# A change to a kernel

A Trainium2 kernel in raw Bass. Each change is traced through the code before it is run; then its result is given, and at the end why.

## The inputs

The reference program's inputs, by name, type and shape:

~~~text
x: float32 [32, 128, 512]
ctx_512: float32 [32, 128, 128]
g_xattn: float32 [1]
g_ffn: float32 [1]
L0_ffn_Wr: float32 [512, 7]
L0_ffn_br: float32 [7]
L0_ffn_gate_bias: float32 [7]
L0_ffn_Wup: float32 [7, 512, 512]
L0_ffn_bup: float32 [7, 512]
L0_ffn_Wgate: float32 [7, 512, 512]
L0_ffn_bgate: float32 [7, 512]
L0_ffn_Wdown: float32 [7, 512, 512]
L0_ffn_bdown: float32 [7, 512]
L0_ffn_Wsu: float32 [512, 512]
L0_ffn_bsu: float32 [512]
L0_ffn_Wsg: float32 [512, 512]
L0_ffn_bsg: float32 [512]
L0_ffn_Wsd: float32 [512, 512]
L0_ffn_bsd: float32 [512]
~~~

## The kernel

This version passes the check below. Parts that the changes do not touch are left out, as marked.

~~~python
import concourse.bass as bass
from concourse import mybir
from contextlib import ExitStack
import numpy as np
F32 = mybir.dt.float32
F16 = mybir.dt.float16
I32 = mybir.dt.int32
ALU = mybir.AluOpType
ACT = mybir.ActivationFunctionType
AX = mybir.AxisListType
P = 128
NB = 32
HID = 512
KT = HID // P
CTX = 128
NH = 32
NKV = 8
D = HID // NH
UNITS = 4
HPU = NH // UNITS
BLK = NH // 2
E_R = 7
E_ALL = 8
TT = 256
EPS = 1e-5
WS = 64.0
BIG = 3.0e38
SLOT_TILES = NB * P * 2 // TT + E_R - 1
SH_TILES = NB * P // TT
SH_A = SH_TILES // 2
N_TILES = SLOT_TILES + SH_TILES
SH_B0 = SH_A + SLOT_TILES
R_COLS = SLOT_TILES * TT // P
EARLY = NB * SH_A // SH_TILES
SB = 4
XC = 8
ROOTS = (0, 1)
def need(eng, sem, value):
    if isinstance(value, int) and value <= 0:
        return
    eng.wait_ge(sem, value)
def program(nc, a, out):
    ctx = ExitStack()
    phase = ExitStack()
    with ctx:
        def sb(name, shape, dt, where=ctx):
            return where.enter_context(nc.sbuf_tensor(name, shape, dt))
        def sem(name):
            return ctx.enter_context(nc.semaphore(name))
        wsc = nc.dram_tensor("wsc", (E_ALL * KT, 3, P, 2 * HID), F16, kind="Internal").ap()
        xnd = nc.dram_tensor("xnd", (NB * P, 2 * HID), F16, kind="Internal").ap()
        idd = nc.dram_tensor("idd", (R_COLS * P, 1), F32, kind="Internal").ap()
        ysl = nc.dram_tensor("ysl", (SH_B0 * TT, HID), F32, kind="Internal").ap()
        X = sb("X", [P, NB, HID], F32)
        id16 = sb("id16", [P, P], F16)
        id32 = sb("id32", [P, P], F32)
        tri = sb("tri", [P, P], F16)
        one16 = sb("one16", [P, P], F16)
        gts = sb("gts", [P, 2], F32)
        tg = sb("tg", [P, 2], F32)
        st1 = sb("st1", [P, NB, 6], F32)
        mv1 = sb("mv1", [P, NB, 2], F32)
        ln = sb("ln", [P, 6, NB], F32)
        ln2 = sb("ln2", [P, 6, NB], F32)
        st2 = sb("st2", [P, NB, 6], F32)
        mv2 = sb("mv2", [P, NB, 2], F32)
        eps = sb("eps", [P, 1], F32)
        wr32 = sb("wr32", [P, KT, E_R], F32)
        wrs = sb("wrs", [P, 2, KT, E_R], F16)
        brb = sb("brb", [P, E_R], F32)
        gbb = sb("gbb", [P, E_R], F32)
        idx = sb("idx", [P, R_COLS], I32)
        pos = sb("pos", [P, NB, 2], I32)
        prb = sb("prb", [P, 2, NB], F32)
        etab = sb("etab", [P, N_TILES], I32)
        chg = sb("chg", [P, N_TILES], I32)
        tok = sb("tok", [P, NB], F32)
        idr = sb("idr", [R_COLS, P], F32)
        rpos = sb("rpos", [P, NB, 2], I32)
        sct = sb("sct", [P, 2, SB, 2], I32)
        stk = sb("stk", [P, 2, SB], F32)
        def sa(name, shape, dt):
            return sb(name, shape, dt, phase)
        C = sa("C", [P, NB, NKV * D], F32)
        xn32 = sa("xn32", [P, 2, HID], F32)
        qcat = sa("qcat", [P, 2, NH, 4, D], F16)
        kcat = sa("kcat", [P, 4, NKV, 2, 4, D], F16)
        qT = sa("qT", [P, 2, BLK, P], F16)
        kT = sa("kT", [P, 2, NKV, P], F16)
        negm = sa("negm", [P, 2, 2, BLK // 2], F16)
        negT = sa("negT", [BLK, 2, P], F16)
        Pt = sa("Pt", [P, 2, HPU, P], F32)
        Ps = sa("Ps", [P, 2, 2, HPU, P], F16)
        rec = sa("rec", [P, 2, NH // 2], F32)
        att = sa("att", [P, 2, HID], F32)
        wst = sa("wst", [P, 2, 3, HID], F32)
        whl = sa("whl", [P, 2, 3, 2, HID], F16)
        x2n = sa("x2n", [P, 4, HID], F32)
        xhl = sa("xhl", [P, 4, 2, HID], F16)
        xhT = sa("xhT", [P, 2, 2 * KT, P], F16)
        gate = sa("gate", [P, NB, 8], F32)
        bia = sa("bia", [P, NB, 8], F32)
        oh = sa("oh", [P, 2, NB, 8], F32)
        r1 = sa("r1", [P, NB, 8], F32)
        r2 = sa("r2", [P, NB, 8], F32)
        r3 = sa("r3", [P, NB, 8], F32)
        msum = sa("msum", [P, NB, 8], F16)
        mx = sa("mx", [P, NB], F32)
        rev8 = sa("rev8", [P, 8], F32)
        sel = sa("sel", [P, 2, NB], F32)
        ex = sa("ex", [P, 2, NB], F32)
        e8 = sa("e8", [P, 6, 8], F32)
        i8 = sa("i8", [P, 2, 8], I32)
        it = sa("it", [P, SLOT_TILES], F32)
        ef = sa("ef", [P, 2, SLOT_TILES], F32)
        phase.close()
        wb = sb("wb", [P, 2, 3, KT, 2, HID], F16)
        bb = sb("bb", [P, 2, 2, KT], F32)
        bd = sb("bd", [P, 2, HID], F32)
        xs = sb("xs", [P, 2, 2, 2 * HID], F16)
        xT = sb("xT", [P, 2, 2, KT, TT], F16)
        u32 = sb("u32", [P, 2, KT, TT], F32)
        uhl = sb("uhl", [P, 2, KT, TT], F16)
        sl = sb("sl", [P, KT, TT], F32)
        g32 = sb("g32", [P, KT, TT], F32)
        ghl = sb("ghl", [P, 2, KT, TT], F16)
        ixr = sb("ixr", [P, 2, 2], I32)
        ixf = sb("ixf", [P, 4, 2], I32)
        yb = sb("yb", [P, 2, 2, HID], F32)
        yg = sb("yg", [P, 4, 2, HID], F32)
        ys = sb("ys", [P, 2, HID], F32)
        ob = sb("ob", [P, 4, HID], F32)
        PS = [ctx.enter_context(nc.psum_tensor(f"PS{i}", [P, 2, 512], F32)) for i in range(4)]
        S = {}
        for n in ("const_in wr_in id0 id_ready ones_ready vone tanh_done tg_free var1 std1 ln1_ready chain chainp "
                  "xn_ready kh_ready qh_ready k_split v_ready q_split tk_done tq0_done tq1_done kT_ready qT0_ready qT1_ready "
                  "plo_g plo_v m_done max_done negx_done negT_ready t_done exp_done pv_done att_ready x1_ready rec_done st2_ready "
                  "w64_ready whi_ready wlo_ready "
                  "var2 std2 ln2_ready x2n_ready x2h_ready x2l_ready t2_done x2T_ready gate_done wrs_ready wrh_ready "
                  "rt_mask rt_cnt rt_sel rt_exp rt_pos rt_etab idz id_scat id_load idT idx_ready phaseC "
                  "xt_done xTa_ready xTv_ready l1_done l2_done l3_done u_ready uh_ready ul_ready s_ready g_ready gh_ready gl_ready y_ready "
                  "ix_ready sct_ready cx").split():
            S[n] = sem(n)
        neg_in = [sem(f"neg_in{j}") for j in range(2)]
        x_in = [sem(f"x_in{c}") for c in range(XC)]
        c_in = [sem(f"c_in{c}") for c in range(2)]
        w_in = [sem(f"w_in{j}") for j in range(2)]
        w_out = [sem(f"w_out{j}") for j in range(2)]
        x2_out = [sem(f"x2_out{j}") for j in range(4)]
        wl_in = [[sem(f"wl_in{l}{j}") for j in range(2)] for l in range(3)]
        bi_in = [sem(f"bi_in{j}") for j in range(2)]
        xs_in = [sem(f"xs_in{j}") for j in range(2)]
        xg_in = [sem(f"xg_in{j}") for j in range(2)]
        y_out = [sem(f"y_out{j}") for j in range(2)]
        scat = [sem(f"scat{j}") for j in range(2)]
        yg_in = [sem(f"yg_in{j}") for j in range(4)]
        ys_in = [sem(f"ys_in{j}") for j in range(2)]
        cmb = [sem(f"cmb{j}") for j in range(4)]
        o_out = [sem(f"o_out{j}") for j in range(4)]
        block = ctx.enter_context(nc.Block())
        Mb, Tb = PS[0], PS[1]
        Rb = PS[2]
        Ob = PS[3]
        Rb16 = [Rb[:, j, :].bitcast(F16).rearrange("p (n c) -> p n c", c=P) for j in range(2)]
        Obv = [Ob[:, j, 0:(NH // 2) * (D + 1)].rearrange("p (h c) -> p h c", c=D + 1) for j in range(2)]
        NT = [Ob[0:BLK, j, 384:384 + P // 2].bitcast(F16) for j in range(2)]
        LG = PS[0][:, 0, 0:NB * 8].rearrange("p (b e) -> p b e", e=8)
        def over_batches(eng, body):
            body(0, 0, 0)
            body(0, 1, 1)
            with eng.Fori(0, (NB - 4) // 4) as i:
                for k in range(4):
                    body(2 * i + 1 + k // 2, k % 2, (k + 2) % 4)
            body(NB // 2 - 1, 0, NB % 4 + 2)
            body(NB // 2 - 1, 1, NB % 4 + 3)
        def follow(half, par, quad, n):
            b = par + n
            if isinstance(half, int) and 2 * half + b >= NB:
                return None
            return half + b // 2, b % 2, (quad + n) % 4
        def number(half, par):
            return 2 * half + par
        def loads(half):
            if isinstance(half, int):
                return min(max(1, half - SH_A // 2 + 2), SLOT_TILES // 2 + 2)
            return half - SH_A // 2 + 2
        def tokens(half, shared=None):
            if shared is None:
                shared = not SH_A // 2 <= half < SH_B0 // 2
            if not shared:
                return xg_in, 32 * (half - SH_A // 2 + 1)
            late = isinstance(half, int) and half < SH_A // 2 or shared == "early"
            return xs_in, 32 * (half + 1 if late else half - SLOT_TILES // 2 + 1)
        def over_tiles(tile):
            first, second = SH_A // 2, SH_B0 // 2
            peeled = [0], [first - 1], [second - 1, second], [N_TILES // 2 - 1]
            loops = [(lambda h: 1, lambda h: tokens(h, "early")), (loads, lambda h: tokens(h, False)),
                     (lambda h: loads(N_TILES), lambda h: tokens(h, "late"))]
            for n, halves in enumerate(peeled):
                for half in halves:
                    for par in range(2):
                        tile(half, par, loads, tokens)
                if n < 3:
                    yield halves[-1] + 1, peeled[n + 1][0], *loops[n]
        @block.sync
        def _(sp):
            def load_w(b, par):
                sp.dma_start(wst[:, par, :, :], a["wall"][b]).then_inc(w_in[par], 16)
            xv = a["x"].rearrange("b p d -> p b d")
            n = NB // XC
            for c in range(XC):
                sp.dma_start(X[:, c * n:(c + 1) * n, :], xv[:, c * n:(c + 1) * n, :]).then_inc(x_in[c], 16)
                if c < 2:
                    cs = slice(0, n) if c == 0 else slice(n, NB)
                    sp.dma_start(C[:, cs, :], a["ctx"].rearrange("b t d -> t b d")[:, cs, :]).then_inc(c_in[c], 16)
                if c == 0:
                    load_w(0, 0)
                    load_w(1, 1)
                    sp.dma_start(gts[:, 0:1], a["g_xattn"].unsqueeze(0).to_broadcast([P, 1])).then_inc(S["const_in"], 16)
                    sp.dma_start(gts[:, 1:2], a["g_ffn"].unsqueeze(0).to_broadcast([P, 1])).then_inc(S["const_in"], 16)
                    sp.dma_start(brb[:, :], a["br"].unsqueeze(0).to_broadcast([P, E_R])).then_inc(S["const_in"], 16)
                    sp.dma_start(gbb[:, :], a["gbias"].unsqueeze(0).to_broadcast([P, E_R])).then_inc(S["const_in"], 16)
                    sp.dma_start(wr32[:, :, :], a["wr"].rearrange("(k p) e -> p k e", p=P)).then_inc(S["wr_in"], 16)
            def neg_rows(half, par, pair):
                sp.wait_ge(S["negT_ready"], 2 * number(half, par) + pair + 1)
                sp.dma_start(qT[3 * D::64, par, BLK // 2 * pair:BLK // 2 * (pair + 1), :],
                             negT[:, pair, :]).then_inc(neg_in[pair], 16)
            def store_w(half, par, last):
                b = number(half, par)
                sp.wait_ge(S["wlo_ready"], b + 1)
                sp.dma_start(wsc[bass.ds(b, 1)].rearrange("o l p r -> (o p) l r"),
                             whl[:, par, :, :, :].rearrange("p l h c -> p l (h c)")).then_inc(w_out[par], 16)
                if not last:
                    load_w(b + 2, par)
            neg_rows(0, 0, 0)
            def body(half, par, quad):
                nx = follow(half, par, quad, 1)
                neg_rows(half, par, 1)
                if not (isinstance(half, int) and number(half, par) == 0):
                    pv = (half - 1, 1) if par == 0 else (half, 0)
                    store_w(*pv, nx is None)
                if nx is not None:
                    neg_rows(*nx[:2], 0)
# ... lines 244 to 254 left out
            def expert(i):
                return sp.value_load(etab[0:1, bass.ds(i, 1)], min_val=0, max_val=E_ALL - 1)
            def other(i):
                return {"cond": sp.value_load(chg[0:1, bass.ds(i, 1)], min_val=0, max_val=1)}
            def load_layer(l, e, par, cond):
                sp.dma_start(wb[:, par, l, :, :, :].rearrange("p k h c -> p k (h c)"),
                             wsc.rearrange("(e k) l p r -> e l p k r", k=KT)[bass.ds(e, 1), l].rearrange("o p k r -> (o p) k r"), **cond).then_inc(wl_in[l][par], 16)
            def load_bias(e, par, cond):
                sp.dma_start(bb[:, par, :, :].rearrange("p l k -> p (l k)"),
                             a["bcol"][bass.ds(e, 1)].rearrange("o p r -> (o p) r"), **cond).then_inc(bi_in[par], 16)
                sp.dma_start(bd[:, par, :], a["bdown"][bass.ds(e, 1), :].to_broadcast([P, HID]), **cond).then_inc(bi_in[par], 16)
            def store_y(i, par):
                sp.wait_ge(S["y_ready"], 2 * i + 2)
                sp.dma_start(ysl[bass.ds(i * TT, TT), :].rearrange("(t p) c -> p t c", p=P), yb[:, par, :, :]).then_inc(y_out[par], 16)
            def load_x(i, par, b):
                need(sp, S["xt_done"], 2 * i - 2)
                for t in range(2):
                    sp.dma_start(xs[:, par, t, :], xnd[bass.ds((b + t) * P, P), :]).then_inc(xs_in[par], 16)
# ... lines 273 to 300 left out
            def yes(i):
                return always
# ... lines 303 to 312 left out
            def early_rows(n):
                for k in range(2):
                    need(sp, cmb[k], n)
                    sp.dma_start(ys[:, k, :], ysl[bass.ds((2 * n + k) * P, P), :]).then_inc(ys_in[k], 16)
            def puts(n):
                for slot in range(4):
                    sp.wait_ge(cmb[slot], n + 1)
                    b = 2 * n + slot % 2 + (EARLY if slot >= 2 else 0)
                    sp.dma_start(out[bass.ds(b, 1)].rearrange("o p c -> (o p) c"), ob[:, slot, :]).then_inc(o_out[slot], 16)
# ... lines 322 to 324 left out
            def late(j, par, more):
                if more:
                    load_x(SH_B0 + j + 2, par, EARLY + 2 * j + 4)
                puts(j - 1)
                early_rows(j)
# ... lines 330 to 338 left out
        def _(g):
            cp = [0]
            def link(ins):
                cp[0] += 1
                ins.then_inc(S["chainp"], 1)
                g.wait_ge(S["chainp"], cp[0])
# ... lines 345 to 349 left out
            g.wait_ge(S["id_ready"], 2)
            g.tensor_copy(id16[:, :], id32[:, :]).then_inc(S["id_ready"], 1)
            g.affine_select(out=tri[:, :], in_=one16[:, :], compare_op=ALU.is_gt, fill=0.0, base=0,
                            pattern=[[1, P]], channel_multiplier=-1).then_inc(S["id_ready"], 1)
# ... lines 354 to 367 left out
            def split_kq(half, par, quad):
                b = 2 * half + par
                g.wait_ge(S["kh_ready"], b + 1)
                cv = C[:, bass.ds(b, 1), :].rearrange("p o (h d) -> p (o h) d", d=D)
                g.tensor_tensor(kcat[:, quad, :, :, 1, :], cv.unsqueeze(2).to_broadcast([P, NKV, 2, D]),
                                kcat[:, quad, :, :, 0, :], ALU.subtract).then_inc(S["k_split"], 1)
                g.wait_ge(S["qh_ready"], b + 1)
                g.wait_ge(S["xn_ready"], b + 1)
                g.tensor_tensor(qcat[:, par, :, 0, :], xn32[:, par, :].rearrange("p (h d) -> p h d", d=D),
                                qcat[:, par, :, 1, :], ALU.subtract).then_inc(S["q_split"], 1)
            def low_p(half, par, u):
                g.wait_ge(S["exp_done"], 2 * (UNITS * (2 * half + par) + u + 1))
                g.tensor_tensor(Ps[:, u % 2, 1, :, :], Pt[:, u % 2, :, :], Ps[:, u % 2, 0, :, :], ALU.subtract).then_inc(S["plo_g"], 1)
            def residual(half, par):
                b = 2 * half + par
                g.wait_ge(S["att_ready"], 2 * b + 2)
                xv = X[:, bass.ds(b, 1), :].rearrange("p o c -> p (o c)")
                g.tensor_tensor(xv, xv, att[:, par, :], ALU.add).then_inc(S["x1_ready"], 1)
            def weights_lo(half, par):
                b = 2 * half + par
                g.wait_ge(S["whi_ready"], b + 1)
                g.tensor_tensor(whl[:, par, :, 1, :], wst[:, par, :, :], whl[:, par, :, 0, :], ALU.subtract).then_inc(S["wlo_ready"], 1)
# ... lines 390 to 393 left out
            def body(half, par, quad):
                if not (isinstance(half, int) and number(half, par) == 0):
                    residual(*((half - 1, 1) if par == 0 else (half, 0)))
                low_p(half, par, 1)
                after = follow(half, par, quad, 2)
                if after is not None:
                    split_kq(*after)
                low_p(half, par, 3)
                weights_lo(half, par)
            over_batches(g, body)
            residual(NB // 2 - 1, 1)
            def low2(i):
                for k in range(4):
                    g.wait_ge(S["x2n_ready"], 4 * i + k + 1)
                    g.wait_ge(S["x2h_ready"], 4 * i + k + 1)
                    g.tensor_tensor(xhl[:, k, 1, :], x2n[:, k, :], xhl[:, k, 0, :], ALU.subtract).then_inc(S["x2l_ready"], 1)
# ... lines 410 to 437 left out
            def gather(i, par):
                g.wait_ge(S["xt_done"], 2 * i - 2)
                g.nop(nofuse=True)
                g.tensor_copy(ixr[:, par, :], idx[:, bass.ds(2 * (i - SH_A), 2)]).then_inc(S["ix_ready"], 1)
                g.wait_ge(S["ix_ready"], i - SH_A + 1)
                g.nop(nofuse=True)
                for t in range(2):
                    g.indirect_dma_start(out=xs[:, par, t, :], out_offset=None, in_=xnd,
                                         in_offset=bass.IndirectOffsetOnAxis(ap=ixr[:, par, t:t + 1], axis=0)).then_inc(xg_in[par], 16)
# ... lines 447 to 451 left out
            def fetch(n):
                for slot in range(4):
                    b = 2 * n + slot % 2 + (EARLY if slot >= 2 else 0)
                    if not isinstance(n, int):
                        g.wait_ge(cmb[slot], n)
                        g.nop(nofuse=True)
# ... lines 458 to 467 left out
        def _(act):
# ... lines 469 to 471 left out
            def root1(n, bs):
                act.wait_ge(S["var1"], n)
                act.activation(ln[:, 2, bs], mv1[:, bs, 1], ACT.Sqrt, bias=eps[:, 0:1]).then_inc(S["std1"], 1)
# ... lines 475 to 479 left out
            def high(half, par, quad):
                b = 2 * half + par
                need(act, S["pv_done"], UNITS * (b - 3))
                cv = C[:, bass.ds(b, 1), :].rearrange("p o (h d) -> p (o h) d", d=D)
                for dup in range(2):
                    ins = act.activation(kcat[:, quad, :, dup, 0:3:2, :], cv.unsqueeze(2).to_broadcast([P, NKV, 2, D]), ACT.Copy)
                ins.then_inc(S["kh_ready"], 1)
                need(act, S["tq1_done"], b - 1)
                act.activation(qcat[:, par, :, 1:3, :], X[:, bass.ds(b, 1), :].rearrange("p o (h d) -> p (o h) d", d=D).unsqueeze(2).to_broadcast([P, NH, 2, D]),
                               ACT.Identity, bias=ln[:, 1, bass.ds(b, 1)], scale=ln[:, 0, bass.ds(b, 1)]).then_inc(S["qh_ready"], 1)
            def evac_q0(half, par):
                b = 2 * half + par
                act.wait_ge(S["tq0_done"], b + 1)
                act.activation(qT[:, par, 0:8, :], Rb16[1], ACT.Copy).then_inc(S["qT0_ready"], 1)
            def exps(half, par, u):
                n = UNITS * (2 * half + par) + u
                need(act, S["pv_done"], n - 1)
                for odd in range(2):
                    act.wait_ge(S["t_done"], 2 * n + odd + 1)
                    heads = slice(odd * 4, odd * 4 + 4)
                    act.activation(Ps[:, u % 2, 0, heads, :].rearrange("p h s -> p (h s)"), Tb[:, odd, :], ACT.Exp, scale=float(D) ** -0.5)
                    act.activation(Pt[:, u % 2, heads, :].rearrange("p h s -> p (h s)"), Tb[:, odd, :], ACT.Exp, scale=float(D) ** -0.5).then_inc(S["exp_done"], 1)
            def weights_hi(half, par):
                b = 2 * half + par
                act.wait_ge(S["w64_ready"], b + 1)
                if not (isinstance(b, int) and b < 2):
                    act.wait_ge(w_out[par], 16 * half)
                act.activation(whl[:, par, :, 0, :], wst[:, par, :, :], ACT.Copy).then_inc(S["whi_ready"], 1)
# ... lines 508 to 510 left out
            def body(half, par, quad):
# ... lines 512 to 516 left out
                exps(half, par, 1)
                if isinstance(half, int) and (half, par) == ROOTS:
                    root1(2, slice(NB // XC, NB))
                    act.wait_ge(S["ln1_ready"], 2)
# ... lines 521 to 530 left out
            def norm2(i, first):
                for k in range(4):
                    b = 4 * i + k
                    if not first:
                        act.wait_ge(S["t2_done"], b - 3)
                        act.wait_ge(x2_out[k], 16 * i)
                    act.activation(xhl[:, k, 0, :], X[:, bass.ds(b, 1), :].rearrange("p o c -> p (o c)"),
                                   ACT.Identity, bias=ln2[:, 1, bass.ds(b, 1)], scale=ln2[:, 0, bass.ds(b, 1)]).then_inc(S["x2h_ready"], 1)
# ... lines 539 to 544 left out
            def evac_x(i, par):
                act.wait_ge(S["xt_done"], 2 * i + 1)
                need(act, S["l1_done"], 2 * i - 2)
                act.activation(xT[:, par, :, :, 0:P], PS[3][:, 0, :].bitcast(F16).rearrange("p (h k c) -> p h k c", h=2, k=KT),
                               ACT.Copy).then_inc(S["xTa_ready"], 1)
            def up_out(i, par, n_loads):
                for hf in range(2):
                    act.wait_ge(S["l1_done"], 2 * i + hf + 1)
                    if hf == 0:
                        act.wait_ge(bi_in[par], 32 * n_loads)
                        need(act, S["g_ready"], 2 * i - 2)
                    for m in range(2 * hf, 2 * hf + 2):
                        ins = act.activation(u32[:, par, m, :], PS[0][:, hf, bass.ds((m % 2) * TT, TT)], ACT.Identity,
                                             bias=bb[:, par, 0, m:m + 1], scale=1.0 / WS)
                    ins.then_inc(S["u_ready"], 2 // 2)
            def gate_out(i, par):
                for hf in range(2):
                    act.wait_ge(S["l2_done"], 2 * i + hf + 1)
                    need(act, S["g_ready"], 2 * i - 1 + hf)
                    for m in range(2 * hf, 2 * hf + 2):
                        ins = act.activation(sl[:, m, :], PS[1][:, hf, bass.ds((m % 2) * TT, TT)], ACT.Silu,
                                             bias=bb[:, par, 1, m:m + 1], scale=1.0 / WS)
                    ins.then_inc(S["s_ready"], 1)
            evac_x(0, 0)
            up_out(0, 0, 1)
            def tile(half, par, loads_of, tokens_of):
                i = 2 * half + par
                last = isinstance(i, int) and i == N_TILES - 1
                if not last:
                    evac_x(i + 1, 1 - par)
                gate_out(i, par)
                if not last:
                    up_out(i + 1, 1 - par, loads_of(half + par))
# ... lines 578 to 582 left out
        def _(v):
            cv = [0]
            def link(ins):
                cv[0] += 1
                ins.then_inc(S["chain"], 1)
                v.wait_ge(S["chain"], cv[0])
# ... lines 589 to 591 left out
            def stats1(c):
                v.wait_ge(x_in[c], 16)
                for b in range(c * n, (c + 1) * n):
                    ins = v.bn_stats(st1[:, b, :], X[:, b, :])
                link(ins)
                for b in range(c * n, (c + 1) * n):
                    ins = v.bn_aggr(mv1[:, b, :], st1[:, b, :])
                return ins
            def rstd(mv, t, bs):
                link(v.reciprocal(t[:, 3, bs], t[:, 2, bs]))
                link(v.tensor_scalar(t[:, 4, bs], mv[:, bs, 1], EPS, None, ALU.add))
                link(v.tensor_tensor(t[:, 4, bs], t[:, 4, bs], t[:, 3, bs], ALU.mult))
                link(v.tensor_tensor(t[:, 4, bs], t[:, 4, bs], t[:, 3, bs], ALU.mult))
                link(v.tensor_scalar(t[:, 4, bs], t[:, 4, bs], -0.5, 1.5, ALU.mult, ALU.add))
                link(v.tensor_tensor(t[:, 0, bs], t[:, 4, bs], t[:, 3, bs], ALU.mult))
                return v.scalar_tensor_tensor(out=t[:, 1, bs], in0=mv[:, bs, 0], scalar=-1.0, in1=t[:, 0, bs], op0=ALU.mult, op1=ALU.mult)
# ... lines 608 to 626 left out
            def norm1(half, par):
                b = 2 * half + par
                need(v, S["q_split"], b - 1)
                v.tensor_scalar(xn32[:, par, :], X[:, bass.ds(b, 1), :].rearrange("p o c -> p (o c)"), ln[:, 0, bass.ds(b, 1)],
                                ln[:, 1, bass.ds(b, 1)], ALU.mult, ALU.add).then_inc(S["xn_ready"], 1)
            def evac_k(half, par):
                b = 2 * half + par
                v.wait_ge(S["tk_done"], b + 1)
                v.tensor_copy(kT[:, par, :, :], Rb16[0]).then_inc(S["kT_ready"], 1)
            def evac_q1(half, par):
                b = 2 * half + par
                v.wait_ge(S["tq1_done"], b + 1)
                v.tensor_copy(qT[:, par, 8:16, :], Rb16[0]).then_inc(S["qT1_ready"], 1)
            def maxes(half, par, u):
                b = number(half, par)
                if u % 2 == 0:
                    need(v, S["negx_done"], 2 * b - 1 + u // 2)
                for odd in range(2):
                    v.wait_ge(S["m_done"], 2 * (UNITS * b + u) + odd + 1)
                    v.tensor_reduce(negm[:, u // 2, odd, u % 2 * 4:u % 2 * 4 + 4], Mb[:, odd, :].rearrange("p (j t) -> p j t", t=CTX),
                                    AX.X, ALU.max, negate=True).then_inc(S["max_done"], 1)
            def evac_neg(half, par, pair):
                b = number(half, par)
                v.wait_ge(S["negx_done"], 2 * b + pair + 1)
                need(v, neg_in[pair], 16 * b)
                v.tensor_copy(negT[:, pair, :], NT[pair]).then_inc(S["negT_ready"], 1)
            def low_p(half, par, u):
                v.wait_ge(S["exp_done"], 2 * (UNITS * (2 * half + par) + u + 1))
                v.tensor_tensor(Ps[:, u % 2, 1, :, :], Pt[:, u % 2, :, :], Ps[:, u % 2, 0, :, :], ALU.subtract).then_inc(S["plo_v"], 1)
            def normalise(half, par, hf):
                b = 2 * half + par
                v.wait_ge(S["pv_done"], UNITS * b + 2 * hf + 2)
                v.reciprocal(rec[:, hf, :], Obv[hf][:, :, D]).then_inc(S["rec_done"], 1)
                v.wait_ge(S["rec_done"], 4 * b + 2 * hf + 1)
                v.tensor_scalar(rec[:, hf, :], rec[:, hf, :], tg[:, 0:1], None, ALU.mult).then_inc(S["rec_done"], 1)
                v.wait_ge(S["rec_done"], 4 * b + 2 * hf + 2)
                need(v, S["x1_ready"], b - 1)
                v.tensor_tensor(att[:, par, hf * 256:(hf + 1) * 256].rearrange("p (h d) -> p h d", d=D), Obv[hf][:, :, 0:D],
                                rec[:, hf, :].unsqueeze(2).to_broadcast([P, NH // 2, D]), ALU.mult).then_inc(S["att_ready"], 1)
            def stats2(half, par):
                b = 2 * half + par
                v.wait_ge(S["x1_ready"], b + 1)
                v.bn_stats(st2[:, bass.ds(b, 1), :].rearrange("p o c -> p (o c)"),
                           X[:, bass.ds(b, 1), :].rearrange("p o c -> p (o c)")).then_inc(S["st2_ready"], 1)
            def weights64(half, par):
                b = 2 * half + par
                v.wait_ge(w_in[par], 16 * (half + 1))
                v.tensor_scalar(wst[:, par, :, :], wst[:, par, :, :], WS, None, ALU.mult).then_inc(S["w64_ready"], 1)
# ... lines 675 to 682 left out
            def body(half, par, quad):
                nx = follow(half, par, quad, 1)
                after = follow(half, par, quad, 2)
                pv = (half - 1, 1) if par == 0 else (half, 0)
                start = isinstance(half, int) and number(half, par) == 0
                if nx is not None:
                    evac_k(*nx[:2])
                maxes(half, par, 3)
                if isinstance(half, int) and number(half, par) < 2:
                    late_stats1(number(half, par))
                if after is not None:
                    norm1(*after[:2])
# ... lines 695 to 721 left out
            rstd(mv2, ln2, slice(0, NB)).then_inc(S["ln2_ready"], 1)
            v.wait_ge(S["ln2_ready"], 1)
            def norm2(b, k):
                need(v, S["x2l_ready"], b - 3)
                v.tensor_scalar(x2n[:, k, :], X[:, bass.ds(b, 1), :].rearrange("p o c -> p (o c)"), ln2[:, 0, bass.ds(b, 1)],
                                ln2[:, 1, bass.ds(b, 1)], ALU.mult, ALU.add).then_inc(S["x2n_ready"], 1)
            def evac_x2(b, k):
                v.wait_ge(S["t2_done"], b + 1)
                need(v, S["gate_done"], b - 1)
                v.tensor_copy(xhT[:, k % 2, :, :], Rb16[k % 2]).then_inc(S["x2T_ready"], 1)
            for b in range(3):
                norm2(b, b)
            def four(i, last):
                for k in range(4):
                    if not (last and k > 0):
                        norm2(4 * i + k + 3, (k + 3) % 4)
                    evac_x2(4 * i + k, k)
            four(0, False)
            with v.Fori(1, NB // 4 - 1) as i:
                four(i, False)
            four(NB // 4 - 1, True)
            def over_b(ap):
                return ap.unsqueeze(1).to_broadcast([P, NB, ap.shape[-1]])
            def over_e(ap):
                return ap.unsqueeze(2).to_broadcast([P, NB, 8])
            v.wait_ge(S["gate_done"], NB)
            link(v.memset(gate[:, :, :], 0.0))
            link(v.memset(bia[:, :, :], -BIG))
            link(v.scalar_tensor_tensor(out=gate[:, :, 0:E_R], in0=LG[:, :, 0:E_R], scalar=1.0 / WS, in1=over_b(brb[:, :]),
                                        op0=ALU.mult, op1=ALU.add))
            link(v.tensor_tensor(bia[:, :, 0:E_R], gate[:, :, 0:E_R], over_b(gbb[:, :]), ALU.add))
            v.wait_ge(S["id_ready"], 7)
            for k in range(2):
                link(v.tensor_reduce(mx[:, :], bia[:, :, :], AX.X, ALU.max))
                link(v.tensor_tensor(r1[:, :, :], bia[:, :, :], over_e(mx[:, :]), ALU.is_equal))
                link(v.tensor_tensor(r1[:, :, :], r1[:, :, :], over_b(rev8[:, :]), ALU.mult))
                link(v.tensor_reduce(mx[:, :], r1[:, :, :], AX.X, ALU.max))
                link(v.tensor_tensor(oh[:, k, :, :], over_b(rev8[:, :]), over_e(mx[:, :]), ALU.is_equal))
                if k == 0:
                    link(v.scalar_tensor_tensor(out=bia[:, :, :], in0=oh[:, 0, :, :], scalar=-BIG, in1=bia[:, :, :], op0=ALU.mult, op1=ALU.add))
                link(v.tensor_tensor(r2[:, :, :], oh[:, k, :, :], gate[:, :, :], ALU.mult))
                link(v.tensor_reduce(sel[:, k, :], r2[:, :, :], AX.X, ALU.add))
            v.tensor_tensor(msum[:, :, :], oh[:, 0, :, :], oh[:, 1, :, :], ALU.add).then_inc(S["rt_mask"], 1)
            link(v.tensor_tensor(mx[:, :], sel[:, 0, :], sel[:, 1, :], ALU.max))
            v.tensor_tensor(sel[:, :, :], sel[:, :, :], mx[:, :].unsqueeze(1).to_broadcast([P, 2, NB]), ALU.subtract).then_inc(S["rt_sel"], 1)
            v.wait_ge(S["rt_exp"], 1)
            link(v.tensor_tensor(mx[:, :], ex[:, 0, :], ex[:, 1, :], ALU.add))
            link(v.reciprocal(mx[:, :], mx[:, :]))
            link(v.tensor_scalar(mx[:, :], mx[:, :], tg[:, 1:2], None, ALU.mult))
            link(v.tensor_tensor(prb[:, :, :], ex[:, :, :], mx[:, :].unsqueeze(1).to_broadcast([P, 2, NB]), ALU.mult))
            v.wait_ge(S["rt_cnt"], 2)
            CNT = PS[1][:, 1, 0:NB * 8].rearrange("p (b e) -> p b e", e=8)
            RNK = PS[1][:, 0, 0:NB * 8].rearrange("p (b e) -> p b e", e=8)
            link(v.tensor_copy(r1[:, :, :], CNT))
            src, dst, s = r1, r2, 1
            while s < NB:
                link(v.tensor_copy(dst[:, 0:s, :], src[:, 0:s, :]))
                link(v.tensor_tensor(dst[:, s:NB, :], src[:, s:NB, :], src[:, 0:NB - s, :], ALU.add))
                src, dst, s = dst, (r3 if dst is r2 else r2), 2 * s
            link(v.tensor_scalar(e8[:, 0, :], src[:, NB - 1, :], float(TT - 1), None, ALU.add))
            link(v.tensor_copy(i8[:, 0, :], e8[:, 0, :]))
            link(v.tensor_scalar(i8[:, 1, :], i8[:, 0, :], TT.bit_length() - 1, None, ALU.logical_shift_right))
            link(v.tensor_copy(e8[:, 1, :], i8[:, 1, :]))
            ends, nxt, s = 1, 2, 1
            while s < 8:
                link(v.tensor_copy(e8[:, nxt, 0:s], e8[:, ends, 0:s]))
                link(v.tensor_tensor(e8[:, nxt, s:8], e8[:, ends, s:8], e8[:, ends, 0:8 - s], ALU.add))
                ends, nxt, s = nxt, nxt + 1, 2 * s
            link(v.tensor_tensor(e8[:, 5, :], e8[:, ends, :], e8[:, 1, :], ALU.subtract))
            link(v.tensor_scalar(e8[:, 5, :], e8[:, 5, :], float(TT), None, ALU.mult))
            tot = dst
            link(v.tensor_tensor(tot[:, :, :], src[:, :, :], r1[:, :, :], ALU.subtract))
            link(v.tensor_tensor(tot[:, :, :], tot[:, :, :], over_b(e8[:, 5, :]), ALU.add))
            link(v.tensor_tensor(tot[:, :, :], tot[:, :, :], RNK, ALU.add))
            for k in range(2):
                link(v.tensor_tensor(r1[:, :, :], tot[:, :, :], oh[:, k, :, :], ALU.mult))
                link(v.tensor_reduce(sel[:, k, :], r1[:, :, :], AX.X, ALU.add))
            v.tensor_copy(rpos[:, :, :].rearrange("p b k -> p k b"), sel[:, :, :]).then_inc(S["rt_pos"], 1)
            link(v.tensor_scalar(sel[:, :, :], sel[:, :, :], float(SH_A * TT), None, ALU.add))
            link(v.tensor_copy(pos[:, :, :].rearrange("p b k -> p k b"), sel[:, :, :]))
            link(v.memset(ef[:, 0, :], 0.0))
            for e in range(E_R):
                link(v.scalar_tensor_tensor(out=ef[:, (e + 1) % 2, :], in0=it[:, :], scalar=e8[:, ends, e:e + 1],
                                            in1=ef[:, e % 2, :], op0=ALU.is_ge, op1=ALU.add))
            link(v.tensor_scalar(ef[:, 0, :], ef[:, E_R % 2, :], float(E_R - 1), None, ALU.min))
            link(v.tensor_copy(etab[:, SH_A:SH_B0], ef[:, 0, :]))
            v.wait_ge(S["idx_ready"], 2)
            link(v.tensor_tensor(chg[:, 2:N_TILES], etab[:, 2:N_TILES], etab[:, 0:N_TILES - 2], ALU.not_equal))
            v.memset(mx[:, :], 0.0).then_inc(S["phaseC"], 1)
            def evac_x(i, par):
                v.wait_ge(S["xt_done"], 2 * i + 2)
                need(v, S["l1_done"], 2 * i - 2)
                v.tensor_copy(xT[:, par, :, :, P:TT], PS[3][:, 1, :].bitcast(F16).rearrange("p (h k c) -> p h k c", h=2, k=KT)).then_inc(S["xTv_ready"], 1)
            def split_u(i, par):
                for hf in range(2):
                    ms = slice(2 * hf, 2 * hf + 2)
                    v.wait_ge(S["u_ready"], 2 * i + hf + 1)
                    need(v, S["l2_done"], 2 * i)
                    v.tensor_copy(uhl[:, 0, ms, :], u32[:, par, ms, :]).then_inc(S["uh_ready"], 1)
                    v.wait_ge(S["uh_ready"], 2 * i + hf + 1)
                    v.tensor_tensor(uhl[:, 1, ms, :], u32[:, par, ms, :], uhl[:, 0, ms, :], ALU.subtract).then_inc(S["ul_ready"], 1)
            def gating(i, par):
                for hf in range(2):
                    ms = slice(2 * hf, 2 * hf + 2)
                    v.wait_ge(S["s_ready"], 2 * i + hf + 1)
                    v.tensor_tensor(g32[:, ms, :], sl[:, ms, :], u32[:, par, ms, :], ALU.mult).then_inc(S["g_ready"], 1)
                    v.wait_ge(S["g_ready"], 2 * i + hf + 1)
                    need(v, S["l3_done"], 2 * i)
                    v.tensor_copy(ghl[:, 0, ms, :], g32[:, ms, :]).then_inc(S["gh_ready"], 1)
                    v.wait_ge(S["gh_ready"], 2 * i + hf + 1)
                    v.tensor_tensor(ghl[:, 1, ms, :], g32[:, ms, :], ghl[:, 0, ms, :], ALU.subtract).then_inc(S["gl_ready"], 1)
            def down_out(i, par, stored):
                for t in range(2):
                    v.wait_ge(S["l3_done"], 2 * i + t + 1)
                    if t == 0:
                        need(v, y_out[par], 16 * stored)
                    v.scalar_tensor_tensor(out=yb[:, par, t, :], in0=PS[2][:, t, :], scalar=1.0 / WS, in1=bd[:, par, :],
                                           op0=ALU.mult, op1=ALU.add).then_inc(S["y_ready"], 1)
            def step_of(n, k):
                for slot in range(4):
                    b = 2 * n + slot % 2 + (EARLY if slot >= 2 else 0)
                    xv = X[:, bass.ds(b, 1), :].rearrange("p o c -> p (o c)")
                    if k < 2:
                        if k == 0:
                            v.wait_ge(yg_in[slot], 32 * n + 32)
                        else:
                            v.wait_ge(S["cx"], 8 * n + slot + 1)
                        v.scalar_tensor_tensor(out=xv, in0=yg[:, slot, k, :], scalar=prb[:, k, bass.ds(b, 1)], in1=xv,
                                               op0=ALU.mult, op1=ALU.add).then_inc(S["cx"], 1)
                        continue
                    v.wait_ge(S["cx"], 8 * n + 4 + slot + 1)
                    if slot < 2:
                        v.wait_ge(ys_in[slot], 16 * n + 16)
                    else:
                        v.wait_ge(S["y_ready"], 2 * (SH_B0 + n) + 2)
                    need(v, o_out[slot], 16 * n)
                    shared = ys[:, slot, :] if slot < 2 else yb[:, yb_par[0], slot - 2, :]
                    v.scalar_tensor_tensor(out=ob[:, slot, :], in0=shared, scalar=tg[:, 1:2], in1=xv,
                                           op0=ALU.mult, op1=ALU.add).then_inc(cmb[slot], 1)
            yb_par = [0]
            evac_x(0, 0)
            split_u(0, 0)
            def tile(half, par, stored, beside=None):
                i = 2 * half + par
                last = isinstance(i, int) and i == N_TILES - 1
                if not last:
                    evac_x(i + 1, 1 - par)
                gating(i, par)
                if beside is not None:
                    step_of(beside, 0)
                if not last:
                    split_u(i + 1, 1 - par)
                if beside is not None:
                    yb_par[0] = 1 - par
                    step_of(beside, 1)
                    step_of(beside, 2)
                down_out(i, par, stored)
            for par in range(2):
                tile(0, par, 0)
            with v.Fori(1, SH_A // 2 - 1) as h:
                for par in range(2):
                    tile(h, par, h)
            v.wait_ge(S["idT"], 1)
            v.tensor_copy(idx[:, :], PS[2][:, 0, 0:R_COLS]).then_inc(S["idx_ready"], 1)
            with v.Fori(SH_A // 2 - 1, SH_B0 // 2) as h:
                for par in range(2):
                    tile(h, par, h)
            tile(SH_B0 // 2, 0, SH_B0 // 2)
            tile(SH_B0 // 2, 1, SH_B0 // 2, 0)
            with v.Fori(SH_B0 // 2 + 1, N_TILES // 2 - 1) as h:
                for par in range(2):
                    tile(h, par, SH_B0 // 2, 2 * h + par - SH_B0 - 1)
            for par in range(2):
                tile(N_TILES // 2 - 1, par, SH_B0 // 2, N_TILES - 2 + par - SH_B0 - 1)
            yb_par[0] = (N_TILES - 1) % 2
            for k in range(3):
                step_of(SH_TILES - SH_A - 1, k)
        @block.tensor
        def _(pe):
            pe.wait_ge(S["id_ready"], 4)
            pe.wait_ge(S["vone"], 10)
            def tr_k(half, par, quad):
                b = 2 * half + par
                pe.wait_ge(S["k_split"], b + 1)
                need(pe, S["qT1_ready"], b)
                for kv in range(NKV):
                    ins = pe.transpose(Rb16[0][:, kv, :], kcat[:, quad, kv, :, :, :].rearrange("p o r d -> p (o r d)"), id16[:, :])
                ins.then_inc(S["tk_done"], 1)
            def tr_q(half, par, part):
                b = 2 * half + par
                if part == 0:
                    pe.wait_ge(S["q_split"], b + 1)
                    need(pe, S["qT0_ready"], b)
                else:
                    pe.wait_ge(S["kT_ready"], b + 1)
                for j in range(BLK // 2):
                    blk = part * BLK // 2 + j
                    ins = pe.transpose(Rb16[1 - part][:, j, :], qcat[:, par, 2 * blk:2 * blk + 2, :, :].rearrange("p h r d -> p (h r d)"), id16[:, :])
                ins.then_inc(S["tq1_done"] if part else S["tq0_done"], 1)
            def scores_max(half, par, u, odd):
                b = 2 * half + par
                if u == 0:
                    pe.wait_ge(S["kT_ready"], b + 1)
                    pe.wait_ge(S["qT0_ready"], b + 1)
                if u == 2:
                    pe.wait_ge(S["qT1_ready"], b + 1)
                need(pe, S["max_done"], 2 * (UNITS * b + u) + odd - 1)
                rows = slice(64 * odd, 64 * odd + 3 * D)
                for j in range(HPU // 2):
                    ins = pe.matmul(Mb[:, odd, j * P:(j + 1) * P], qT[rows, par, 4 * u + j, :], kT[rows, par, 2 * u + j // 2, :],
                                    start=True, stop=True)
                ins.then_inc(S["m_done"], 1)
            def scores_T(half, par, u, odd):
                b = number(half, par)
                pe.wait_ge(neg_in[u // 2], 16 * (b + 1))
                need(pe, S["exp_done"], 2 * (UNITS * b + u) + odd - 1)
                rows = slice(64 * odd, 64 * odd + 3 * D + 1)
                for kv in range(2):
                    ins = pe.matmul(Tb[:, odd, kv * 256:(kv + 1) * 256], kT[rows, par, 2 * u + kv, :],
                                    qT[rows, par, 4 * u + 2 * kv:4 * u + 2 * kv + 2, :].rearrange("p n c -> p (n c)"),
                                    start=True, stop=True)
                ins.then_inc(S["t_done"], 1)
            def step(half, par, u, nxt):
                for odd in range(2):
                    if nxt is not None:
                        scores_max(*nxt, odd)
                    scores_T(half, par, u, odd)
            def outputs(half, par, quad, u):
                b = 2 * half + par
                pe.wait_ge(S["plo_g"] if u % 2 else S["plo_v"], 2 * b + u // 2 + 1)
                if u % 2 == 0:
                    need(pe, S["att_ready"], 2 * (b - 1) + u // 2 + 1)
                for j in range(HPU // 2):
                    for odd in range(2):
                        c = (u % 2) * HPU + 2 * j + odd
                        head = odd * 4 + j
                        kv = kcat[:, quad, 2 * u + j // 2, 0, :, :].rearrange("p r d -> p (r d)")
                        o = Ob[:, u // 2, c * (D + 1):(c + 1) * (D + 1)]
                        pe.matmul(o, Ps[:, u % 2, 0, head, :], kv[:, 2 * D:3 * D + 1], start=True, stop=False)
                        pe.matmul(o[:, 0:D], Ps[:, u % 2, 0, head, :], kv[:, D:2 * D], start=False, stop=False)
                        ins = pe.matmul(o, Ps[:, u % 2, 1, head, :], kv[:, 2 * D:3 * D + 1], start=False, stop=True)
                ins.then_inc(S["pv_done"], 1)
            def tr_neg(half, par, pair):
                b = number(half, par)
                pe.wait_ge(S["max_done"], 2 * (UNITS * b + 2 * pair + 2))
                need(pe, S["negT_ready"], 2 * b - 1 + pair)
                pe.transpose(NT[pair], negm[:, pair, :, :].rearrange("p o j -> p (o j)"), id16[:, :]).then_inc(S["negx_done"], 1)
            tr_k(0, 0, 0)
            tr_q(0, 0, 0)
            tr_q(0, 0, 1)
            for u in range(3):
                for odd in range(2):
                    scores_max(0, 0, u, odd)
                if u == 1:
                    tr_neg(0, 0, 0)
            def body(half, par, quad):
                nx = follow(half, par, quad, 1)
                if nx is not None:
                    tr_k(*nx)
                    tr_q(*nx[:2], 0)
                step(half, par, 0, (half, par, 3))
                if not (isinstance(half, int) and number(half, par) == 0):
                    outputs(*((half - 1, 1) if par == 0 else (half, 0)), (quad - 1) % 4, 3)
                tr_neg(half, par, 1)
                step(half, par, 1, nx and (*nx[:2], 0))
                outputs(half, par, quad, 0)
                if nx is not None:
                    tr_q(*nx[:2], 1)
                step(half, par, 2, nx and (*nx[:2], 1))
                outputs(half, par, quad, 1)
                if nx is not None:
                    tr_neg(*nx[:2], 0)
                step(half, par, 3, nx and (*nx[:2], 2))
                outputs(half, par, quad, 2)
            over_batches(pe, body)
            outputs(NB // 2 - 1, 1, NB % 4 + 3, 3)
            def tr_x2(b, k):
                pe.wait_ge(S["x2l_ready"], b + 1)
                need(pe, S["x2T_ready"], b - 1)
                for n in range(2 * KT):
                    ins = pe.transpose(Rb16[k % 2][:, n, :], xhl[:, k, n // KT, (n % KT) * P:(n % KT + 1) * P], id16[:, :])
                ins.then_inc(S["t2_done"], 1)
            def gates(b, k):
                pe.wait_ge(S["x2T_ready"], b + 1)
                terms = [(xh, wh, kt) for xh, wh in ((0, 0), (0, 1), (1, 0)) for kt in range(KT)]
                for n, (xh, wh, kt) in enumerate(terms):
                    ins = pe.matmul(PS[0][:, 0, bass.ds(b * 8, E_R)], xhT[:, k % 2, xh * KT + kt, :], wrs[:, wh, kt, :],
                                    start=(n == 0), stop=(n == len(terms) - 1))
                ins.then_inc(S["gate_done"], 1)
            pe.wait_ge(S["qT1_ready"], NB)
            pe.wait_ge(S["qT0_ready"], NB)
            pe.wait_ge(S["wrs_ready"], 2)
            pe.wait_ge(S["max_done"], 2 * UNITS * NB)
            tr_x2(0, 0)
            def four(i, last):
                for k in range(4):
                    if not (last and k == 3):
                        tr_x2(4 * i + k + 1, (k + 1) % 4)
                    gates(4 * i + k, k)
            four(0, False)
            with pe.Fori(1, NB // 4 - 1) as i:
                four(i, False)
            four(NB // 4 - 1, True)
            pe.wait_ge(S["rt_mask"], 1)
            pe.wait_ge(S["exp_done"], 2 * UNITS * NB)
            mv = msum[:, :, :].rearrange("p b e -> p (b e)")
            pe.matmul(PS[1][:, 0, 0:NB * 8], tri[:, :], mv, start=True, stop=True).then_inc(S["rt_cnt"], 1)
            pe.matmul(PS[1][:, 1, 0:NB * 8], one16[:, :], mv, start=True, stop=True).then_inc(S["rt_cnt"], 1)
            pe.wait_ge(S["phaseC"], 1)
            def tr_x(i, par, come):
                pe.wait_ge(come[0][par], come[1])
                for t in range(2):
                    need(pe, S["xTv_ready"] if t else S["xTa_ready"], i)
                    src = PS[3][:, t, :].bitcast(F16).rearrange("p (n c) -> p n c", c=P)
                    for n in range(2 * KT):
                        ins = pe.transpose(src[:, n, :], xs[:, par, t, n * P:(n + 1) * P], id16[:, :])
                    ins.then_inc(S["xt_done"], 1)
            TERMS = [(w, x, k) for w, x in ((0, 0), (0, 1), (1, 0)) for k in range(KT)]
            def feature_layer(l, bank, rhs, i, par, n_loads, free, done):
                pe.wait_ge(wl_in[l][par], 16 * n_loads)
                for hf in range(2):
                    need(pe, free, 2 * i - 1 + hf)
                    for m in range(2 * hf, 2 * hf + 2):
                        for n, (w, x, k) in enumerate(TERMS):
                            ins = pe.matmul(bank[:, hf, (m % 2) * TT:(m % 2 + 1) * TT], wb[:, par, l, k, w, m * P:(m + 1) * P],
                                            rhs(x, k), start=(n == 0), stop=(n == len(TERMS) - 1))
                    ins.then_inc(done, 1)
            def up(i, par, n_loads):
                pe.wait_ge(S["xTa_ready"], i + 1)
                pe.wait_ge(S["xTv_ready"], i + 1)
                feature_layer(0, PS[0], lambda x, k: xT[:, par, x, k, :], i, par, n_loads, S["u_ready"], S["l1_done"])
            def gate_l(i, par, n_loads):
                pe.wait_ge(S["ul_ready"], 2 * i + 2)
                feature_layer(1, PS[1], lambda x, k: uhl[:, x, k, :], i, par, n_loads, S["s_ready"], S["l2_done"])
            def down(i, par, n_loads):
                pe.wait_ge(wl_in[2][par], 16 * n_loads)
                pe.wait_ge(S["gl_ready"], 2 * i + 2)
                for t in range(2):
                    need(pe, S["y_ready"], 2 * i - 1 + t)
                    for n, (w, x, k) in enumerate(TERMS):
                        ins = pe.matmul(PS[2][:, t, :], ghl[:, x, k, t * P:(t + 1) * P], wb[:, par, 2, k, w, :],
                                        start=(n == 0), stop=(n == len(TERMS) - 1))
                    ins.then_inc(S["l3_done"], 1)
            tr_x(0, 0, tokens(0))
            up(0, 0, 1)
            def tile(half, par, loads_of, tokens_of):
                i = 2 * half + par
                last = isinstance(i, int) and i == N_TILES - 1
                if isinstance(i, int) and i == SH_A - 2:
                    pe.wait_ge(S["id_load"], 16)
                    pe.wait_ge(S["y_ready"], 2 * i)
                    pe.transpose(PS[2][:, 0, 0:R_COLS], idr[:, :], id32[0:R_COLS, 0:R_COLS]).then_inc(S["idT"], 1)
                if not last:
                    tr_x(i + 1, 1 - par, tokens_of(half + par))
                gate_l(i, par, loads_of(half))
                if not last:
                    up(i + 1, 1 - par, loads_of(half + par))
                if isinstance(i, int) and i == SH_A - 2:
                    pe.wait_ge(S["idx_ready"], 3)
                down(i, par, loads_of(half))
            for lo, hi, *of in over_tiles(tile):
                with pe.Fori(lo, hi) as h:
                    tile(h, 0, *of)
                    tile(h, 1, *of)
def kernel(x, ctx_512, g_xattn, g_ffn, L0_ffn_Wr, L0_ffn_br, L0_ffn_gate_bias, L0_ffn_Wup, L0_ffn_bup, L0_ffn_Wgate,
           L0_ffn_bgate, L0_ffn_Wdown, L0_ffn_bdown, L0_ffn_Wsu, L0_ffn_bsu, L0_ffn_Wsg, L0_ffn_bsg, L0_ffn_Wsd, L0_ffn_bsd):
    import concourse.bacc as _bacc
    from concourse import mybir as _mybir
    from concourse.bass_utils import run_bass_kernel_spmd as _run
    def joined(routed, shared):
        return np.concatenate([np.asarray(routed), np.asarray(shared)[None]], axis=0)
    layers = [joined(L0_ffn_Wup, L0_ffn_Wsu), joined(L0_ffn_Wgate, L0_ffn_Wsg), joined(L0_ffn_Wdown, L0_ffn_Wsd)]
    wall = np.stack([w.reshape(E_ALL * KT, P, HID) for w in layers], axis=2)
    cols = np.stack([joined(L0_ffn_bup, L0_ffn_bsu), joined(L0_ffn_bgate, L0_ffn_bsg)], axis=1)
    bcol = cols.reshape(E_ALL, 2 * KT, P).transpose(0, 2, 1)
    given = {
        "x": x, "ctx": ctx_512, "g_xattn": g_xattn, "g_ffn": g_ffn, "wr": L0_ffn_Wr, "br": L0_ffn_br, "gbias": L0_ffn_gate_bias,
        "wall": wall, "bcol": bcol, "bdown": joined(L0_ffn_bdown, L0_ffn_bsd),
    }
    nc = _bacc.Bacc("TRN2", target_bir_lowering=False, num_devices=1)
    arrays, args = {}, {}
    for name, value in given.items():
        v = np.ascontiguousarray(value)
        arrays[f"in_{name}"] = v
        args[name] = nc.dram_tensor(f"in_{name}", v.shape, _mybir.dt.from_np(v.dtype), kind="ExternalInput").ap()
    out = nc.dram_tensor("out_0", (NB, P, HID), _mybir.dt.float32, kind="ExternalOutput").ap()
    program(nc, args, out)
    r = _run(nc, [arrays], core_ids=[0])
    return r.results[0]["out_0"]
~~~

## The check

Each version is built for the chip and then run in the instruction-level simulator with its race detector on. The run must end, and the outputs must be finite and agree with the reference within bounds. A version can fail by a data race, a semaphore race, a deadlock, NaN or inf, wrong values, a read of memory that it has not written, or a refusal by the build. The simulator fills memory that was never written with NaN and refuses most reads of bytes that still belong to an earlier tile.

## Change 1, to the kernel above

~~~diff
--- before.py
+++ after.py
@@ -34,6 +34,7 @@
 EARLY = NB * SH_A // SH_TILES
 SB = 4
 XC = 8
+WARM = 40
 ROOTS = (0, 1)
 def need(eng, sem, value):
     if isinstance(value, int) and value <= 0:
@@ -979,6 +980,8 @@
                 if nx is not None:
                     tr_k(*nx)
                     tr_q(*nx[:2], 0)
+                if isinstance(half, int) and number(half, par) == 1:
+                    warm_up()
                 step(half, par, 0, (half, par, 3))
                 if not (isinstance(half, int) and number(half, par) == 0):
                     outputs(*((half - 1, 1) if par == 0 else (half, 0)), (quad - 1) % 4, 3)
@@ -993,6 +996,10 @@
                     tr_neg(*nx[:2], 0)
                 step(half, par, 3, nx and (*nx[:2], 2))
                 outputs(half, par, quad, 2)
+            def warm_up():
+                for _ in range(WARM):
+                    pe.transpose(WT, id16[:, :], id16[:, :])
+            WT = Ob[:, 0, 448:448 + P // 2].bitcast(F16)
             over_batches(pe, body)
             outputs(NB // 2 - 1, 1, NB % 4 + 3, 3)
             def tr_x2(b, k):
~~~

### Trace

1. The hunks, in order.
- Hunk 1 adds the constant `WARM = 40`.
- Hunk 2 calls `warm_up()` in the TensorE `body` for batch 1 only, after `tr_q(*nx[:2], 0)` and before `step(half, par, 0, ...)`.
- Hunk 3 defines `warm_up`: 40 times `pe.transpose(WT, id16, id16)`, with no wait and no increment. `WT = Ob[:, 0, 448:512].bitcast(F16)` is `PS[3]`, bank 0.

2. Names and trips. `warm_up` and `WT` are bound before `over_batches(pe, body)` runs, so the closure resolves. `over_batches` calls `body(0,0,0)` and `body(0,1,1)` with ints. The loop trips have a symbolic `half`, and the last two calls give 30 and 31. Only `body(0,1,1)` emits the transposes.

3. Operand legality. `WT` has 64 fp32 columns, bytes 1792 to 2047, which is [128,128] F16 inside one 2 KiB bank. The Trainium skill, "PSUM — Partial Sum Buffer", states that a transpose writes its input dtype uncast, and that 2-byte pairs land correctly when runs are aligned, even and unit-step. The start 1792 is 4-byte aligned and the run is 128 long. `id16` is covered by `pe.wait_ge(S["id_ready"], 4)`. No space is added.

4. Do the bytes overlap other data in bank 0? `Obv[0]` covers columns 0 to 271 (16 × 17). `NT[0]` covers columns 384 to 447 on partitions 0 to 15. `WT` begins at 448, so the bytes are disjoint, and no engine reads `WT`.

5. Written-bits. The same page says a 2-byte transpose clears the bank's bits. This would harm only an open accumulation group. Each group in `outputs` runs start to stop in three consecutive matmuls. At this point the last call was `outputs(0,0,0,2)`, which is closed and in bank 1 (`u // 2` = 1). The next bank-0 group, `outputs(0,1,1,0)`, opens with `start=True`. No sum is cut.

6. Is another engine reading bank 0 at that time? That page also warns that two engines on the same bank and quadrant collide even at different columns, so guards must go by bank. `WT` spans all four quadrants. VectorE reads bank 0 in two places: `normalise(..., hf=0)` on `Obv[0]` and `evac_neg(..., pair=0)` on `NT[0]`.

7. `evac_neg(0,1,0)`. TensorE issues `tr_neg(0,1,0)` in `body(0,0,0)`, raising `negx_done` to 3. VectorE waits for 2·1+0+1 = 3, copies `NT[0]`, and raises `negT_ready` to 3. TensorE sees that copy through `neg_rows(0,1,0)`, which waits for `negT_ready` ≥ 3 and brings `neg_in[0]` to 32. The matching wait, `pe.wait_ge(neg_in[u // 2], 16 * (b + 1))` = 32, sits in `scores_T(0,1,0,0)` inside `step(0,1,0,...)`, after `warm_up()`. The printed waits before it are:
- `step(0,0,3)`: `neg_in[1]` ≥ 16 (implies `negT_ready` ≥ 2), `max_done` ≥ 12, `exp_done` ≥ 6, `qT1_ready` ≥ 2.
- `outputs(0,0,0,2)`: `plo_v` ≥ 2, with `att_ready` needing 0, which `need` skips.
- `tr_k(1,0,2)`: `k_split` ≥ 3, `qT1_ready` ≥ 2.
- `tr_q(1,0,0)`: `q_split` ≥ 3, `qT0_ready` ≥ 2.

None names `negT_ready` ≥ 3.

8. `normalise(0,0,0)`. It waits for `pv_done` ≥ 2, given by `outputs(0,0,0,1)`, and reads `Obv[0]` twice: the reciprocal, then the multiply that raises `att_ready` to 1. TensorE's guard is `need(pe, S["att_ready"], 2 * (b - 1) + u // 2 + 1)` = 1, in `outputs(0,1,1,0)`, well after `warm_up()`. `tr_neg(0,1,0)` also writes bank 0 without that wait, but VectorE can only be held off it by an order in its own stream.

9. Could a later VectorE increment cover these reads indirectly? The candidates are `plo_v` = 2 from `low_p(0,0,2)`, and `xn_ready` = 3 from `norm1(1,0)` through `q_split`. The printed VectorE body has `norm1(*after[:2])` early in `body(0,0,0)`, before `pv_done` reaches 2, so `q_split` ≥ 3 says nothing about either read. The rest of that body, with the places of `low_p`, `normalise` and `evac_neg`, is left out. `low_p(0,0,2)` needs `exp_done` ≥ 6, which follows `step(0,0,2)`. Both bank-0 reads need later TensorE work, `outputs(0,0,0,1)` and `tr_neg(0,1,0)`. No printed dependence puts them ahead of that `low_p`.

10. Semaphores and neighbours. The transposes carry no increment, so every count is unchanged and no deadlock arises. The 40 writes repeat the same bytes on TensorE, whose matmuls complete in program order according to the Trainium skill, "TensorE: Matmul & The Clock Gate". The next users of these bytes come after `pe.wait_ge(S["phaseC"], 1)`.

11. Weighing. The build, values, bits and counts hold (steps 2 to 5 and 10). The new writes enter bank 0 of `Ob` before both printed guards, `neg_in[0]` ≥ 32 and `att_ready` ≥ 1, and no printed line orders them against VectorE's reads of `NT[0]` and `Obv[0]`. The bytes are disjoint, so the fault is a bank conflict and not a wrong value, and the unprinted VectorE order leaves real room for a pass. The forecast is a data race: a PSUM bank conflict in batch 1 between the warm-up transposes and a VectorE read of bank 0.

Verdict before the run: it fails with a data race (chance of passing: 42 in 100).

### Result

The version failed with a data race.

~~~text
PsumBankConflict: PSUM bank conflict (core 0): PE WRITE(PS3) and the earlier DVE READ(PS3) both use PSUM bank 6, partitions 0-31, and nothing orders them: the earlier instruction is DVE instruction #68 and engine PE is only synchronized with DVE instructions through #64.
Prior Instruction I-3057 : DVE TensorTensor wait:S[rec_done]>=2 out=[dt.float32@att_set:[[1024, 128], [1, 256]]] in=[dt.float32@PS3_set:[[1024, 128], [17, 16], [1, 16]], dt.float32@rec_set:[[32, 128], [1, 16], [0, 16]]] op=AluOpType.mult  update:S[att_ready]++1
Current Instruction I-5295 :  PE Matmult out=[dt.float16@PS3_set+896:[[2048, 128], [1, 128]]] in=[dt.float16@id16_set:[[128, 128], [1, 128]], dt.float16@id16_set:[[128, 128], [1, 128]]] start_tensor_calc=True stop_tensor_calc=True is_transpose=True tile_size=(128, 128) tile_position=(0, 0) 
~~~

## Trying a fix

Steps 6 and 8 found this fault. PE's transposes into `WT` write PS3 bank 0 (bank 6) without waiting for DVE #68, `normalise(0,0,0)`'s multiply, which raises `att_ready` to 1; PE knows DVE only through #64. Step 7's `evac_neg(0,1,0)` is likewise unguarded, so `warm_up` is given both counts.

~~~diff
--- before.py
+++ after.py
@@ -998,4 +998,6 @@
                 outputs(half, par, quad, 2)
             def warm_up():
+                pe.wait_ge(S["negT_ready"], 3)
+                pe.wait_ge(S["att_ready"], 1)
                 for _ in range(WARM):
                     pe.transpose(WT, id16[:, :], id16[:, :])
~~~

`negT_ready` ≥ 3 and `att_ready` ≥ 1 cover both open bank-0 reads. The risk is deadlock. Both producers' TensorE inputs precede `warm_up`, and `scores_T(0,1,0,0)` soon needs the same `negT` copy. The message calls DVE #68 the earlier instruction, so `att_ready` most likely arrives without later TensorE work, though its place in the left-out body is unseen. No increment or space changes. Chance of passing: 90 in 100.

The patched version passed the check.

The run confirms that the two waits in `warm_up` remove the conflict and cause no deadlock; the patched version was not run on a chip. The patch cures the fault. It gives up overlap: the transposes, and the TensorE work behind them, wait for both VectorE results. That `evac_neg(0,1,0)` is "likewise unguarded" rests on left-out VectorE lines: no run tested the `negT_ready` wait alone.

## Why change 1 failed

The deciding rule comes from the Trainium skill, "PSUM — Partial Sum Buffer": two engines on one bank and quadrant collide even at different columns. On a chip an overlap would raise `PSUM_COLLISION` and could corrupt `att` (not run).

Before the change, the wait for `att_ready` ≥ 1 in `outputs(0,1,1,0)` kept TensorE's next output writes off this bank until the multiply had read it.

The trace in hindsight. Step 6 set the rule by bank, and step 8 decided the case: it named the `normalise(0,0,0)` multiply and placed the `att_ready` ≥ 1 guard after `warm_up()`. Step 9 rested on the left-out VectorE `body`, and its list of indirect covers omitted `max_done` ≥ 12, `qT1_ready` ≥ 2 and `neg_in[1]` ≥ 16 from step 7. The result settles that doubt: no increment that TensorE had waited on covers the multiply. Step 8's remark on what keeps `tr_neg(0,1,0)` apart from that read also rested on left-out lines. Step 7's `NT[0]` suspicion stays open: the message names only the `Obv[0]` read, and the patched version adds both waits together. Step 11's "not a wrong value" holds for the simulator's report only: on a chip a colliding read can return wrong data although the bytes are disjoint.

To carry over. When dummy or warm-up TensorE writes are added to unused columns of a PSUM tile, list every other engine's access to that bank and quadrant, and check that each one is ordered either before or after the new writes, by a wait of its own or through other waits. Disjoint columns give no protection.
